# A change to a kernel

A Trainium2 kernel in raw Bass. Each change is traced through the code before it is run; then its result is given, and at the end why.

## The inputs

From the reference program:

~~~python
kernel_name = 'mk_conv_preact_d4_conv_nchw2048_r4_1588b6'
~~~

The reference program's inputs, by name, type and shape:

~~~text
x: float32 [4, 512, 16, 32]
L0_conv_gate_w: float32 [8, 512]
L0_conv_w1: float32 [8, 1024, 512]
L0_conv_w2: float32 [8, 512, 1024]
L0_conv_w3: float32 [8, 1024, 512]
L1_conv_w3: float32 [512, 1, 3]
L1_conv_w7: float32 [512, 1, 7]
L1_conv_w15: float32 [512, 1, 15]
L1_conv_w_mix: float32 [32, 96]
L2_conv_w3: float32 [512, 1, 3]
L2_conv_w7: float32 [512, 1, 7]
L2_conv_w15: float32 [512, 1, 15]
L2_conv_w_mix: float32 [32, 96]
L3_conv_w3: float32 [512, 1, 3]
L3_conv_w7: float32 [512, 1, 7]
L3_conv_w15: float32 [512, 1, 15]
L3_conv_w_mix: float32 [32, 96]
~~~

## The kernel

This version passes the check below. Parts that the changes do not touch are left out, as marked.

~~~python
import concourse.bass as bass
from concourse import mybir
from contextlib import ExitStack
from dataclasses import dataclass
P = 128
BATCH, SEQ, D, F, E = 4, 512, 512, 1024, 8
QUARTERS = SEQ // P
TILES = BATCH * QUARTERS
TOKENS = BATCH * SEQ
TOP_K = 2
KD = D // P
KF = F // P
# ... lines 13 to 15 left out
GROUP_LANES = GROUP // QUARTERS
# ... lines 17 to 22 left out
LAYERS, HEADS, HD = 3, 16, 32
SCALES = (3, 7, 15)
GROUPS = D // HD
COLS = SEQ
SPAN = GROUP_LANES
SPANS = COLS // SPAN
GROUP_SIZE = GROUP * D
PAIR = 2
LEAD = 4
SCALE_AT = (0, (SCALES[0] + 8) * HD, (SCALES[0] + SCALES[1] + 16) * HD)
LAGS = (sum(SCALES) + 8 * len(SCALES)) * HD
CHUNKS_PER_LAYER = GROUPS * HD // P
CHUNKS = 2 * (E - 1)
FILTERS_FREE = 128
ROW_OF_FILTERS = CHUNKS * P // HD * 2 * LAGS + (QUARTERS - 1) * HD
def windows(s):
    return (SCALES[s] + 1) // QUARTERS + 1
# ... lines 40 to 69 left out
HALVES = 6
def same_batches(pair, other):
    return pair is None or other is None or pair == other
# ... lines 73 to 76 left out
    j, pair = PIECES[i]
# ... lines 78 to 93 left out
SHARES = ((1, 0), (2, 0), (1, 1), (2, 1), (4, None), (5, None), (7, None), (3, None), (6, None), (0, None))
SHARE_OF = {(t, pair): max(i for i, (tile, part) in enumerate(SHARES) if tile == t and same_batches(part, pair))
            for t in range(GROUPS // 2) for pair in (0, 1, None)}
def share_first(i):
    tile, pair = SHARES[i]
    return next(n for n, (h, part) in enumerate(LAYER_ORDER) if head_tile(h) == tile and same_batches(part, pair))
def single_free(n):
    _, h, pair = TASKS[n]
    return max((m + 1 for m, (_, head, part) in enumerate(TASKS[:n])
                if SINGLE_SLOT[head] == SINGLE_SLOT[h] and same_batches(part, pair)), default=None)
def slot_free(l, i):
    tile, pair = SHARES[i]
    first = l * LAYER_TASKS + share_first(i)
    return max((n + 1 for n, (_, h, part) in enumerate(TASKS[:first])
                if TILE_SLOT[head_tile(h)] == TILE_SLOT[tile] and same_batches(part, pair)), default=None)
BANKS = 5
SCALED = 2
SQUARES = 6
SQUARE_AT = {**{h: h - 10 for h in range(11, 16)}, **{h: h - 6 for h in range(6, 11)}, **{h: h for h in range(5)}, 5: 0}
REDUCTIONS = ((8, range(11, 16), None), (12, range(6, 11), None), (15, range(0, 3), None),
              (17, range(3, 5), 0), (18, range(5, 6), 0), (20, range(3, 5), 1), (21, range(5, 6), 1))
PARTS = len(REDUCTIONS)
# ... lines 116 to 123 stand in the diff
STORES = ((9, 11, 16, range(BATCH)), (13, 6, 11, range(BATCH)), (19, 0, 6, range(PAIR)),
          (19, 0, 3, range(PAIR, BATCH)), (22, 3, 6, range(PAIR, BATCH)))
def build(nc, x, gate_wT, w13T, w2T, taps, mixT, out):
    f32, f32r, i32, u32 = mybir.dt.float32, mybir.dt.float32r, mybir.dt.int32, mybir.dt.uint32
    ALU, ACT, AX = mybir.AluOpType, mybir.ActivationFunctionType, mybir.AxisListType
    acc = nc.dram_tensor("acc", [TOKENS + P, D], f32).ap()
    filters = nc.dram_tensor("filters", [QUARTERS, HD, ROW_OF_FILTERS], f32).ap()
    with ExitStack() as ctx:
        def sb(name, shape, dt=f32):
            return ctx.enter_context(nc.sbuf_tensor(name, shape, dt))
        def sem(name):
            return ctx.enter_context(nc.semaphore(name))
        ident = sb("ident", [P, P])
        group_mean = sb("group_mean", [P, P])
        whole = sb("whole", [P, P])
        y_row = sb("y_row", [P, D])
        to_row = sb("to_row", [P, 1 + COLUMNS], i32)
        put = sb("put", [P, 1], i32)
        row_value = sb("row_value", [P, 1 + COLUMNS])
        table = sb("table", [1, E + PAIR], i32)
        lasting = Lasting(ident, group_mean, whole, y_row, to_row, put, row_value, table, sem("filters_out"), sem("down_done"), sem("w13_ok"), sem("w2_ok"), sem("added"), sem("sp_passed"), sem("pair_end_ok"))
# ... lines 145 to 148 left out
class Lasting:
    ident: object
    group_mean: object
# ... lines 152 to 169 left out
def experts_part(nc, block, lasting_ctx, x, gate_wT, w13T, w2T, acc, taps, mixT, filters, lasting):
    f32, f32r, i32, u32 = mybir.dt.float32, mybir.dt.float32r, mybir.dt.int32, mybir.dt.uint32
    ALU, ACT, AX = mybir.AluOpType, mybir.ActivationFunctionType, mybir.AxisListType
    ident, group_mean, y_row, to_row, put, row_value, table = (
        lasting.ident, lasting.group_mean, lasting.y_row, lasting.to_row, lasting.put, lasting.row_value, lasting.table)
    filters_out, down_done, w13_ok, w2_ok, added, sp_passed = (
        lasting.filters_out, lasting.down_done, lasting.w13_ok, lasting.w2_ok, lasting.added, lasting.sp_passed)
    x_rows = x.rearrange("b (p q) h w -> b p q (h w)", q=QUARTERS)
    normal = nc.dram_tensor("normal", [TOKENS, D], f32).ap()
    normal_rows = normal.rearrange("(b p q) n -> b p q n", b=BATCH, q=QUARTERS)
    with ExitStack() as ctx:
# ... lines 181 to 189 left out
        rows = sb("rows", [P, TILES, D])
        w13_raw = sb("w13_raw", [P, KD, 2, F])
        w2_raw = sb("w2_raw", [P, KF, D])
        w2_hi = sb("w2_hi", [P, KF, D], f32r)
        w2_lo = sb("w2_lo", [P, KF, D], f32r)
# ... lines 195 to 197 left out
        block_row = sb("block_row", [P, D])
# ... lines 199 to 202 left out
        gate_sb = sb("gate_sb", [P, KD, HD])
# ... lines 204 to 210 left out
        mix_sb = late_rows[:, mix_at:mix_at + CHUNKS * 3 * HD].rearrange("p (c s d) -> p c s d", c=CHUNKS, s=3)
# ... lines 212 to 222 left out
        bn = sb("bn", [P, BATCH, QUARTERS, 6])
# ... lines 224 to 246 left out
        pair_over = sb("pair_over", [1, PAIR, TILES])
        pair_end = sb("pair_end", [1, PAIR])
# ... lines 249 to 264 left out
        stat_ps = sem("stat_ps")
# ... lines 266 to 311 left out
        def by_group(q):
            return filters[q, :, q * HD:q * HD + CHUNKS * P // HD * 2 * LAGS].rearrange("r (a n) -> r a n", n=2 * LAGS)
        def columns_of(half):
            return slice(half * F // 2, (half + 1) * F // 2)
        def chunks_of(half):
            return slice(half * HALF, (half + 1) * HALF)
        def pairs_of(quarter):
            return slice(quarter * KF // W2_UNITS, (quarter + 1) * KF // W2_UNITS)
# ... lines 320 to 322 left out
        def load_w2(eng, e, half):
            k = slice(half * KF // 2, (half + 1) * KF // 2)
# ... lines 325 to 338 left out
        def _(sp):
            for b in range(BATCH):
                sp.dma_start(rows[:, b * QUARTERS:(b + 1) * QUARTERS, 0:D], x_rows[b]).then_inc(x_in[b], 16)
            for k in range(KD):
                load_w13(sp, 0, k)
            for b in range(BATCH):
                sp.wait_ge(normed, b + 1)
                sp.dma_start(normal_rows[b], rows[:, b * QUARTERS:(b + 1) * QUARTERS, 0:D]).then_inc(normal_out, 16)
# ... lines 347 to 353 left out
            with sp.Fori(1, E) as e:
# ... lines 355 to 363 left out
                for i in range(2):
                    wait_apart(sp, filter_ok, e * 2 + (i - 1), sp_passed)
                    for q in range(QUARTERS):
                        sp.dma_start(by_group(q)[:, bass.ds(e * 8 + (4 * i - 8), P // HD)],
                                     filter_sb[:, i].rearrange("p s n -> p (s n)")).then_inc(filters_out, 16)
        @block.gpsimd
        def _(pool):
# ... lines 371 to 379 left out
            step(nc.gpsimd.memset(group_mean[:, :], 1.0 / GROUP_LANES))
            blocks = group_mean[:, :].rearrange("p (a c) -> p a c", c=GROUP_LANES)
# ... lines 382 to 395 left out
            step(nc.gpsimd.iota(ids[:, :].rearrange("p (b q) -> p b q", q=QUARTERS),
                                pattern=[[SEQ, BATCH], [1, QUARTERS]], base=1, channel_multiplier=QUARTERS,
# ... lines 398 to 413 left out
            def fetch_rows(g):
                at = slice(g, g + 1) if isinstance(g, int) else bass.ds(g, 1)
# ... lines 416 to 448 left out
        def _(act):
# ... lines 450 to 530 left out
            for i in range(2):
                nc.scalar.activation(filter_sb[:, i, 1].rearrange("p (a d) -> p a d", d=HD),
                                     lasting.whole[:, None, 0:HD].to_broadcast([P, LAGS // HD, HD]), ACT.Copy, scale=0.0).then_inc(filter_zero, 1)
# ... lines 534 to 538 left out
        def _(dve):
# ... lines 540 to 549 left out
            def lane_sums(b, quarters):
                dve.wait_ge(x_in[b], 16)
                for q in quarters:
                    count(nc.vector.bn_stats(bn[:, b, q, :], rows[:, b * QUARTERS + q, 0:D]))
# ... lines 554 to 556 left out
            def deviation(b):
                dve.wait_ge(stat_ps, 2 * b + 1)
                step(nc.vector.tensor_copy(gmv[:, b, :], up_ps[:, 0, 2 * b:2 * b + 2]))
                step(nc.vector.tensor_scalar(dev[:, b, 0:1], mv[:, b, 0:1], gmv[:, b, 0:1], None, ALU.subtract))
                nc.vector.tensor_tensor(dev[:, b, 1:2], dev[:, b, 0:1], dev[:, b, 0:1], ALU.mult).then_inc(centred, 1)
            def variance(b):
                dve.wait_ge(stat_ps, 2 * b + 2)
                nc.vector.tensor_scalar(rstd[:, b, 0:1], up_ps[:, 1, b:b + 1], gmv[:, b, 1:2], EPS, ALU.add, ALU.add).then_inc(rooted, 1)
            def normalise(b):
                dve.wait_ge(rooted, 2 * b + 2)
                step(nc.vector.reciprocal(rstd[:, b, 2:3], rstd[:, b, 1:2]))
                r = rows[:, b * QUARTERS:(b + 1) * QUARTERS, 0:D]
                nc.vector.tensor_scalar(r, r, gmv[:, b, 0:1], rstd[:, b, 2:3], ALU.subtract, ALU.mult).then_inc(normed, 1)
            dve.sem_inc(filters_out, FILTERS_FREE)
            early, late = range(QUARTERS // 2), range(QUARTERS // 2, QUARTERS)
            dve.wait_ge(consts, 1)
            nc.vector.tensor_reduce(pick_expert[:, :], ident[:, :].rearrange("p (k e) -> p e k", k=KD)[:, 0:E, :], axis=AX.X, op=ALU.add).then_inc(pick_expert_ok, 1)
            lane_sums(0, early)
            lane_sums(0, late)
            lane_averages(0)
            lane_sums(1, early)
            deviation(0)
            lane_sums(1, late)
            lane_averages(1)
            for b in range(2, BATCH):
                variance(b - 2)
                lane_sums(b, early)
                deviation(b - 1)
                normalise(b - 2)
                lane_sums(b, late)
# ... lines 587 to 593 left out
            def pick(source, top, which, onehot, t):
# ... lines 595 to 597 left out
                step(nc.vector.tensor_tensor(score[:, t, :], eq[:, t, :], rev[:, None, :].to_broadcast(bc), ALU.mult))
                step(nc.vector.tensor_reduce(best[:, which, t], score[:, t, :], axis=AX.X, op=ALU.max))
                step(nc.vector.tensor_tensor(onehot[:, t], score[:, t, :], best[:, which, t, None].to_broadcast(bc), ALU.is_equal))
            for first_batch, end_batch in ((0, BATCH - 1), (BATCH - 1, BATCH)):
                dve.wait_ge(logits, end_batch)
                t = slice(first_batch * QUARTERS, end_batch * QUARTERS)
                lg = logits_bank(first_batch)[:, 0:TILES * E].rearrange("p (i e) -> p i e", e=E)
                pick(lg, 0, 6, pick1, t)
                step(nc.vector.scalar_tensor_tensor(lg2[:, t, :], pick1[:, t, :], LOW, lg[:, t], ALU.mult, ALU.add))
                pick(lg2, 1, 7, pick2, t)
                nc.vector.tensor_tensor(mask[:, t, :], pick1[:, t, :], pick2[:, t, :], ALU.add).then_inc(mask_ready, 1)
            nc.vector.tensor_tensor(best[:, 2, :], best[:, 1, :], best[:, 0, :], ALU.subtract).then_inc(gap_ready, 1)
            def weigh_picks():
# ... lines 611 to 613 left out
                step(nc.vector.tensor_tensor(pick_weight[:, 1, :], best[:, 3, :], best[:, 5, :], ALU.mult))
                step(nc.vector.tensor_copy(pick_weight[:, 0, :], best[:, 5, :]))
                step(nc.vector.tensor_copy(weight_part[:, 0], pick_weight[:, :, :]))
                count(nc.vector.tensor_tensor(weight_part[:, 1], pick_weight[:, :, :], weight_part[:, 0].bitcast(f32), ALU.subtract))
            dve.wait_ge(ranks, 2)
            step(nc.vector.tensor_copy(totals[:, :, :], hT_ps[:, 4, :].rearrange("p (i e) -> p e i", e=E)))
            step(nc.vector.tensor_tensor_scan(running[:, :, :].rearrange("p e i -> p (e i)"),
                                              restart[:, :, :].rearrange("p e i -> p (e i)"),
                                              totals[:, :, :].rearrange("p e i -> p (e i)"), 0.0, ALU.mult, ALU.add))
# ... lines 623 to 625 left out
            step(nc.vector.tensor_tensor_scan(nblocks[:, 1, :], ones[:, 0:E], nblocks[:, 0, :], 0.0, ALU.mult, ALU.add))
            step(nc.vector.tensor_tensor(nblocks[:, 2, :], nblocks[:, 1, :], nblocks[:, 0, :], ALU.subtract))
            nc.vector.tensor_scalar(table[0:1, 0:E], nblocks[0:1, 1, :], 1.0, None, ALU.subtract).then_inc(table_ready, 1)
            for b in range(PAIR):
                end = (b + 1) * QUARTERS
                count(nc.vector.tensor_scalar(pair_over[0:1, b, :], thresholds[0:1, :], running[0:1, E - 1, end - 1:end], None, ALU.is_lt))
            step(nc.vector.tensor_scalar(nblocks[:, 3, :], nblocks[:, 2, :], float(P), None, ALU.mult))
            step(nc.vector.tensor_tensor(running[:, :, :], running[:, :, :], nblocks[:, 3, :, None].to_broadcast([P, E, TILES]), ALU.add))
            step(nc.vector.tensor_tensor(slot[:, :, :], running[:, :, :].rearrange("p e i -> p i e"),
                                         hT_ps[:, 0, :].rearrange("p (i e) -> p i e", e=E), ALU.subtract))
            step(nc.vector.tensor_tensor(both_slots, slot[:, None, :, :].to_broadcast([P, TOP_K, TILES, E]), both_picks, ALU.mult))
# ... lines 637 to 640 left out
            step(nc.vector.tensor_tensor(slot_base[:, :, :], best[:, 6:8, :], slot_low[:, :, :], ALU.subtract))
            wide = [P, TILES, COLUMNS]
            dve.wait_ge(normal_out, 16 * BATCH)
            for j in range(TOP_K):
# ... lines 645 to 649 left out
                nc.vector.tensor_tensor(id_block[:, j], at_block[:, j], ids[:, :, None].to_broadcast(wide),
                                        ALU.mult).then_inc(id_block_ok, 1)
            def expand_weights():
                flush()
                for j in range(TOP_K):
                    for v in range(PARTS_OF_WEIGHT):
                        nc.vector.tensor_tensor(weight_block[:, j, :, v, :], at_block[:, j],
                                                weight_part[:, v, j, :, None].bitcast(f32).to_broadcast(wide),
                                                ALU.mult).then_inc(weight_block_ok, 1)
# ... lines 659 to 663 left out
            def take_targets():
                step(nc.vector.tensor_scalar(no_row[:, :], row_id[:, :], 0.0, None, ALU.is_equal))
                step(nc.vector.tensor_scalar(no_row[:, :], no_row[:, :], pad_id[:, :], None, ALU.mult))
                count(nc.vector.scalar_tensor_tensor(to_row[:, 1:1 + COLUMNS], row_id[:, :], -1.0, no_row[:, :], ALU.add, ALU.add))
            def take_pair_end():
                step(nc.vector.tensor_reduce(pair_end[0:1, :], pair_over[0:1, :, :], axis=AX.X, op=ALU.add))
                step(nc.vector.tensor_scalar(pair_end[0:1, :], pair_end[0:1, :], nblocks[0:1, 2, E - 1:E], None, ALU.add))
                nc.vector.tensor_scalar(table[0:1, E:E + PAIR], pair_end[0:1, :], 1.0, 16.0, ALU.add, ALU.mult).then_inc(pair_end_ok, 1)
# ... lines 672 to 676 left out
            def split_w13(e, half, chunks=range(KD)):
                for k in chunks:
                    dve.wait_ge(w13_hi_ok, e * W13_UNITS + (half * KD + k + 1))
                    nc.vector.tensor_tensor(w13_lo[:, k, :, columns_of(half)], w13_raw[:, k, :, columns_of(half)],
                                            w13_hi[:, k, :, columns_of(half)].bitcast(f32), ALU.subtract).then_inc(w13_ok, 1)
            def split_w2(e, quarters):
                for q in quarters:
                    dve.wait_ge(w2_hi_ok, e * W2_UNITS + (q + 1))
                    nc.vector.tensor_tensor(w2_lo[:, pairs_of(q)], w2_raw[:, pairs_of(q)], w2_hi[:, pairs_of(q)].bitcast(f32),
                                            ALU.subtract).then_inc(w2_ok, 1)
            def after_first(e, g0):
# ... lines 688 to 692 left out
                for i in range(2):
                    c = bass.ds(e * 2 + (i - 2), 1)
                    tap = 0
                    for s, k in enumerate(SCALES):
                        at = SCALE_AT[s] + (QUARTERS - 1) * HD
                        last = nc.vector.tensor_tensor(
                            filter_sb[:, i, 1, at:at + k * HD].rearrange("p (k d) -> p k d", d=HD),
                            taps_sb[:, c, tap:tap + k].rearrange("p o k -> p (o k)")[:, :, None].to_broadcast([P, k, HD]),
                            mix_sb[:, c, s, :].to_broadcast([P, k, HD]), ALU.mult)
                        tap += k
                    last.then_inc(product_ok, 1)
                for i in range(2):
                    dve.wait_ge(filter_hi_ok, e * 2 + (i - 1))
                    nc.vector.tensor_tensor(filter_sb[:, i, 1].bitcast(f32r), filter_sb[:, i, 1], filter_sb[:, i, 0],
                                            ALU.subtract).then_inc(filter_ok, 1)
            def xT_low(g):
                dve.wait_ge(xT_hi_ok, g + 1)
                nc.vector.tensor_tensor(xT_lo[:, :, :].rearrange("p a n -> p (a n)"), xT_ps[:, :],
                                        xT_hi[:, :, :].rearrange("p a n -> p (a n)").bitcast(f32), ALU.subtract).then_inc(xT_ok, 1)
            def hT_low(g, half):
                dve.wait_ge(hT_hi_ok, 2 * g + (half + 1))
                nc.vector.tensor_tensor(hT_lo[:, chunks_of(half), :], hT_ps[:, chunks_of(half), :],
                                        hT_hi[:, chunks_of(half), :].bitcast(f32), ALU.subtract).then_inc(hT_ok, 1)
            def hide(g, half):
# ... lines 717 to 719 left out
                nc.vector.tensor_tensor(hidden[:, columns_of(half)], silu[:, columns_of(half)], up_ps[:, half, :],
                                        ALU.mult).then_inc(hidden_ok, 1)
# ... lines 722 to 748 left out
        def _(pe):
# ... lines 750 to 755 left out
            def group_means(b):
                pe.wait_ge(averaged, b + 1)
                nc.tensor.matmul(up_ps[:, 0, 2 * b:2 * b + 2], group_mean[:, :], mv[:, b, :], start=True, stop=True).then_inc(stat_ps, 1)
            def group_deviation(b):
                pe.wait_ge(centred, b + 1)
                nc.tensor.matmul(up_ps[:, 1, b:b + 1], group_mean[:, :], dev[:, b, 1:2], start=True, stop=True).then_inc(stat_ps, 1)
            def transpose_batch(b, chunks):
                pe.wait_ge(normed, b + 1)
                for k in chunks:
                    if b:
                        pe.wait_ge(gxT_sb, KD * (b - 1) + k + 1)
                    for q in range(QUARTERS):
                        last = nc.tensor.transpose(gate_banks[k][:, q * P:(q + 1) * P],
                                                   rows[:, b * QUARTERS + q, k * P:(k + 1) * P], ident[:, :])
                    last.then_inc(gxT_ps, 1)
            def gate_product(b, chunks):
                if b and 0 in chunks:
                    pe.wait_ge(logits_T_ok, b)
                for k in chunks:
                    pe.wait_ge(gxT_sb, KD * b + k + 1)
                    last = nc.tensor.matmul(xT_ps[k * HD:(k + 1) * HD, :], gate_sb[:, k, :], gate_xT[:, b % 2, k, :], start=True, stop=True)
                if KD - 1 in chunks:
                    last.then_inc(gate_done, 1)
            def transpose_logits(b):
                pe.wait_ge(logits_T_ok, b + 1)
                pe.wait_ge(pick_expert_ok, 1)
                for q in range(QUARTERS):
                    i = b * QUARTERS + q
# ... lines 784 to 824 left out
            def up_chunk(e, g, half, k):
                pe.wait_ge(w13_ok, e * W13_UNITS + (half * KD + k + 1))
                for a, b in ((xT_hi, w13_hi), (xT_hi, w13_lo), (xT_lo, w13_hi)):
                    for t, o in ((0, gate_ps), (1, up_ps)):
                        last = nc.tensor.matmul(o[:, half, :], a[:, k, :], b[:, k, t, columns_of(half)],
                                                start=(k == 0 and a is xT_hi and b is w13_hi),
                                                stop=(k == KD - 1 and a is xT_lo))
# ... lines 832 to 837 left out
            def down_high(e, g, half):
                pe.wait_ge(hT_hi_ok, 2 * g + (half + 1))
                for k in range(half * HALF, (half + 1) * HALF):
                    if k % 2 == 0:
                        pe.wait_ge(w2_ok, e * W2_UNITS + (k // 2 + 1))
                    for b in (w2_hi, w2_lo):
                        nc.tensor.matmul(y_ps[:, :], hT_hi[:, k, :], b[:, k, :], start=(k == 0 and b is w2_hi), stop=False)
# ... lines 845 to 877 left out
def conv_part(nc, block, lasting_ctx, acc, out, filters, lasting):
    f32, f32r = mybir.dt.float32, mybir.dt.float32r
    ALU, ACT, AX = mybir.AluOpType, mybir.ActivationFunctionType, mybir.AxisListType
    ident, group_mean, whole, filters_out, table = lasting.ident, lasting.group_mean, lasting.whole, lasting.filters_out, lasting.table
    acc_rows = acc[0:TOKENS, :].rearrange("(b p q) n -> b p q n", p=P, q=QUARTERS)
    out_rows = out.rearrange("b (p q) h w -> b p q (h w)", q=QUARTERS)
    phase_rows = filters.rearrange("q r n -> (q r) n")
    begin = (QUARTERS - 1) * HD
    filter_rows = phase_rows[:, begin:begin + CHUNKS * P // HD * 2 * LAGS].rearrange("p (j n) -> p j n", n=LAGS)
    with ExitStack() as ctx:
# ... lines 888 to 893 left out
        split = sb("split", [P, GROUPS, 2, PAIR, LEAD + P, PAIR], f32r)
        stream = sb("stream", [P, GROUPS, COLS])
        rowed = sb("rowed", [P, BATCH, QUARTERS, D])
        ring = sb("ring", [P, RING * 2 * P], f32r)
        shared = sb("shared", [P, SLOTS, 2, PAIR, LEAD + P, PAIR], f32r)
        single = sb("single", [P, SINGLES, PAIR, LEAD + P, PAIR], f32r)
        scaled = [sb(f"scaled{i}", [P, COLS]) for i in range(SCALED)]
        squares = rowed[:, 0:PAIR].rearrange("p b q n -> p (b q) n")[:, 0:SQUARES]
# ... lines 902 to 907 left out
        bn = sb("bn_c", [P, PAIR, QUARTERS, 6])
        lane = sb("lane", [P, PAIR, 2])
        lane_group = sb("lane_group", [P, BATCH, 2])
        lane_dev = sb("lane_dev", [P, PAIR])
        lane_dev2 = sb("lane_dev2", [P, PAIR])
        lane_var = sb("lane_var", [P, PAIR])
        lane_std = sb("lane_std", [P, PAIR])
        lane_rstd = sb("lane_rstd", [P, BATCH])
        stat_ps = ps("stat_ps", [P, 2, 2, SPANS])
# ... lines 917 to 920 left out
        ring_in = [sem(f"ring_in{h}") for h in range(HEADS)]
        shared_ok = sem("shared_ok")
        single_ok = sem("single_ok")
        lane_step = sem("lane_step")
        lane_stat = sem("lane_stat")
        lane_root = sem("lane_root")
        spread = sem("spread")
        first_ok = sem("first_ok")
# ... lines 929 to 944 left out
        def columns(pair):
            return slice(0, COLS) if pair is None else slice(pair * COLS // 2, (pair + 1) * COLS // 2)
        def spans(pair):
            return slice(0, SPANS) if pair is None else slice(pair * SPANS // 2, (pair + 1) * SPANS // 2)
        def batches(pair):
            return range(BATCH) if pair is None else range(PAIR * pair, PAIR * (pair + 1))
        def over_spans(t, pair):
            n = SPANS if pair is None else SPANS // 2
# ... lines 953 to 955 left out
        def split_of(j, part, pair):
            if pair is None:
                return split[:, j, part, :, LEAD:LEAD + P, :].rearrange("p a n c -> p a c n")
            return split[:, j, part, pair, LEAD:LEAD + P, :].rearrange("p n c -> p c n")
        def by_batch(t, pair):
            if pair is None:
                return t.rearrange("p (a c n) -> p a c n", a=PAIR, n=P)
            return t.rearrange("p (c n) -> p c n", n=P)
        def by_token(t, pair):
            if pair is None:
                return t.rearrange("p (a n c) -> p a c n", a=PAIR, n=P)
            return t.rearrange("p (n c) -> p c n", n=P)
        def moving(t, pair, back):
            if pair is None:
# ... lines 970 to 972 left out
        def _(sp):
            def load_rows(b):
                sp.dma_start(rowed[:, b], acc_rows[b]).then_inc(rows_in[b], 16)
            def load_filters(i):
                l, h = HEAD_SEQUENCE[i]
                if RING_AFTER[i] is not None:
# ... lines 979 to 996 left out
            sp.wait_ge(filters_out, FILTERS_FREE + 16 * QUARTERS * CHUNKS)
# ... lines 998 to 1001 left out
            for b in range(PAIR):
# ... lines 1003 to 1006 left out
            sp.wait_ge(rows_in[PAIR - 1], 16)
# ... lines 1008 to 1014 left out
            for tasks, first, end, bs in STORES:
                sp.wait_ge(placed, tasks)
                for b in bs:
                    sp.dma_start(out_rows[b, :, :, first * HD:end * HD], rowed[:, b, :, first * HD:end * HD]).then_inc(stored, 16)
# ... lines 1019 to 1021 left out
        def _(pool):
            def both_parts(t, pair):
                if pair is None:
                    return t[:, :, :, LEAD:LEAD + P, :].rearrange("p v a n c -> p v a (n c)")
                return t[:, :, pair, LEAD:LEAD + P, :].rearrange("p v n c -> p v (n c)")
            def share(l, i):
# ... lines 1028 to 1032 left out
                if slot_free(l, i) is not None:
# ... lines 1034 to 1037 left out
            def tail(n):
# ... lines 1039 to 1043 left out
                if single_free(n) is not None:
# ... lines 1045 to 1060 left out
        def _(act):
            def lane_roots(pair):
                act.wait_ge(lane_step, LANE_STEPS * pair + LANE_VARIANCE)
                nc.scalar.activation(lane_std[:, :], lane_var[:, :], ACT.Sqrt).then_inc(lane_root, 1)
            def take_stream(i):
                j, pair = PIECES[i]
                act.wait_ge(turned, i + 1)
                nc.scalar.activation(stream[:, j, columns(pair)], turn_ps[i % 2][:, columns(pair)], ACT.Copy).then_inc(streamed, 1)
# ... lines 1069 to 1075 left out
            def square(n):
# ... lines 1077 to 1080 left out
                nc.scalar.activation(squares[:, SQUARE_AT[h], columns(pair)], stream[:, h, columns(pair)], ACT.Square).then_inc(squared, 1)
# ... lines 1082 to 1084 left out
            def place(n):
# ... lines 1086 to 1088 left out
                for b in batches(pair):
                    last = nc.scalar.activation(rowed[:, b, :, h * HD:(h + 1) * HD],
                                                turn_ps[k % 2][:, b * P:(b + 1) * P].rearrange("p (q d) -> p q d", d=HD),
                                                ACT.Identity, bias=lane_group[:, b, 0:1])
# ... lines 1093 to 1095 left out
            for i in range(HALVES):
                if i + 1 < HALVES and i != 2:
# ... lines 1098 to 1102 left out
            take_stream(HALVES)
            for i in range(HALVES, len(PIECES)):
                if i + 1 < len(PIECES):
                    take_stream(i + 1)
                high(0, i)
            for l in range(1, LAYERS):
                base = (l - 1) * LAYER_TASKS
                for k in range(TAIL + 3):
                    square(base + k)
                root(l, 0)
                for i in range(2):
                    high(l, i)
                square(base + TAIL + 3)
                high(l, 2)
                square(base + TAIL + 4)
                square(base + TAIL + 5)
                high(l, 3)
                high(l, 4)
                root(l, 1)
                for i in range(5, len(PIECES)):
                    high(l, i)
            for n in range((LAYERS - 1) * LAYER_TASKS, LAYERS * LAYER_TASKS):
                place(n)
        @block.vector
        def _(dve):
            def lane_sums(b):
# ... lines 1129 to 1153 stand in the diff
                dve.wait_ge(spread, pair + 1)
                nc.vector.tensor_copy(rstd[:, spans(pair)], stat_ps[:, 0, 1, spans(pair)]).then_inc(stat_step, 1)
                dve.wait_ge(stat_step, pair + 1)
            def norm_first(i):
                j, pair = PIECES[i]
                dve.wait_ge(streamed, i + 1)
                if i >= SCALED:
                    dve.wait_ge(high_ok, i - SCALED + 1)
                    dve.wait_ge(low_ok, i - SCALED + 1)
                nc.vector.tensor_tensor(by_span(scaled[i % SCALED][:, columns(pair)]), by_span(stream[:, j, columns(pair)]),
                                        over_spans(rstd, pair), ALU.mult).then_inc(normed, 1)
            def norm(l, i):
                j, pair = PIECES[i]
                n = l * len(PIECES) + i
                x = by_span(stream[:, j, columns(pair)])
                t = by_span(scaled[n % SCALED][:, columns(pair)])
                dve.wait_ge(low_ok, n - SCALED + 1)
                dve.wait_ge(high_ok, n - SCALED + 1)
                nc.vector.tensor_tensor(t, x, over_spans(mean, pair), ALU.subtract).then_inc(centred, 1)
                dve.wait_ge(centred, n - len(PIECES) + 1)
                nc.vector.tensor_tensor(t, t, over_spans(rstd, pair), ALU.mult).then_inc(normed, 1)
            def low(l, i):
# ... lines 1176 to 1180 left out
                nc.vector.tensor_tensor(split_of(j, 1, pair), by_batch(scaled[n % SCALED][:, columns(pair)], pair),
                                        split_of(j, 0, pair).bitcast(f32), ALU.subtract).then_inc(low_ok, 1)
            def add(n):
# ... lines 1184 to 1187 left out
                x = by_batch(stream[:, h, columns(pair)], pair)
                nc.vector.tensor_tensor(x, x, by_token(head_ps[n % BANKS][:, columns(pair)], pair), ALU.add).then_inc(summed, 1)
            def reduce(r, last_task, heads, pair):
# ... lines 1191 to 1194 left out
                nc.vector.tensor_reduce(into[:, 0, spans(pair)],
                                        stream[:, heads.start:heads.stop, columns(pair)].rearrange("p n (g f) -> p g n f", f=SPAN),
                                        axis=AX.XY, op=ALU.add).then_inc(reduced, 1)
                dve.wait_ge(squared, last_task + 1)
                first = SQUARE_AT[heads.start]
                nc.vector.tensor_reduce(into[:, 1, spans(pair)],
                                        squares[:, first:first + len(heads), columns(pair)].rearrange("p n (g f) -> p g n f", f=SPAN),
                                        axis=AX.XY, op=ALU.add).then_inc(reduced, 1)
            def stats_begin(l, pair):
                at = STAT_FIRST + STAT_STEPS * (2 * (l - 1) + pair)
                dve.wait_ge(totalled, PARTS * (l - 1) + PART_END[pair])
                g = spans(pair)
                nc.vector.tensor_copy(mean[:, g], stat_ps[:, 0, 0, g]).then_inc(stat_step, 1)
                dve.wait_ge(stat_step, at + 1)
                nc.vector.tensor_tensor(msq[:, g], mean[:, g], mean[:, g], ALU.mult).then_inc(stat_step, 1)
                dve.wait_ge(stat_step, at + 2)
                nc.vector.tensor_tensor(var[:, g], stat_ps[:, 0, 1, g], msq[:, g], ALU.subtract).then_inc(stat_step, 1)
                dve.wait_ge(stat_step, at + 3)
                nc.vector.tensor_scalar(var[:, g], var[:, g], 0.0, EPS, ALU.max, ALU.add).then_inc(stat_step, 1)
            def stats_end(l, pair):
                at = STAT_FIRST + STAT_STEPS * (2 * (l - 1) + pair)
                dve.wait_ge(rooted, 2 * (l - 1) + pair + 1)
                g = spans(pair)
                nc.vector.reciprocal(rstd[:, g], std[:, g]).then_inc(stat_step, 1)
# ... lines 1219 to 1230 stand in the diff
                if i + 1 < HALVES and i != 2:
                    norm_first(i + 1)
                low(0, i)
# ... lines 1234 to 1242 stand in the diff
            for i in range(HALVES, len(PIECES)):
# ... lines 1244 to 1249 stand in the diff
            for l in range(1, LAYERS):
                base = (l - 1) * LAYER_TASKS
                part = PARTS * (l - 1)
                for k in range(EARLY, TAIL):
                    add(base + k)
                    for r, (end, heads, pair) in enumerate(REDUCTIONS):
                        if end == k:
                            reduce(part + r, base + k, heads, pair)
                add(base + TAIL)
                add(base + TAIL + 1)
                reduce(part + 3, base + TAIL + 1, range(3, 5), 0)
                add(base + TAIL + 2)
                reduce(part + 4, base + TAIL + 2, range(5, 6), 0)
                add(base + TAIL + 3)
                stats_begin(l, 0)
                stats_end(l, 0)
                norm(l, 0)
                norm(l, 1)
                low(l, 0)
                add(base + TAIL + 4)
                norm(l, 2)
                low(l, 1)
                reduce(part + 5, base + TAIL + 4, range(3, 5), 1)
                low(l, 2)
                add(base + TAIL + 5)
                reduce(part + 6, base + TAIL + 5, range(5, 6), 1)
                norm(l, 3)
                norm(l, 4)
                low(l, 3)
                stats_begin(l, 1)
                norm(l, 5)
                low(l, 4)
                stats_end(l, 1)
                low(l, 5)
                norm(l, 6)
                for i in range(6, len(PIECES)):
                    if i + 1 < len(PIECES):
                        norm(l, i + 1)
                    low(l, i)
                    if i in EARLY_AT:
                        for k in EARLY_AT[i]:
                            add(base + LAYER_TASKS + k)
            base = (LAYERS - 1) * LAYER_TASKS
            for k in range(EARLY, LAYER_TASKS):
# ... lines 1294 to 1303 stand in the diff
            def spread_lanes(pair):
                pe.wait_ge(lane_step, LANE_STEPS * (pair + 1))
                for b in batches(pair):
                    at = slice(b * P // SPAN, (b + 1) * P // SPAN)
                    ins = nc.tensor.matmul(stat_ps[:, 0, 1, at], lane_rstd[:, b:b + 1].to_broadcast([P, P]), ident[:, 0:P:SPAN], start=True, stop=True)
                ins.then_inc(spread, 1)
            def turn(i):
# ... lines 1311 to 1317 stand in the diff
            def unturn(n):
                l, h, pair = TASKS[n]
                k = n - (LAYERS - 1) * LAYER_TASKS
                pe.wait_ge(summed, n + 1)
                if k >= 2:
                    pe.wait_ge(placed, k - 1)
                for b in batches(pair):
                    last = nc.tensor.transpose(turn_ps[k % 2][:, b * P:(b + 1) * P], stream[:, h, b * P:(b + 1) * P], ident[:, :])
                last.then_inc(unturned, 1)
            def total(l, part):
                end, heads, pair = REDUCTIONS[part]
                r = PARTS * (l - 1) + part
                pe.wait_ge(reduced, 2 * (r + 1))
                if part == PART_END[0]:
                    pe.wait_ge(stat_step, STAT_FIRST + STAT_STEPS * 2 * (l - 1) + STAT_VARIANCE - 1)
                if part == 0:
                    pe.wait_ge(stat_step, STAT_FIRST + STAT_STEPS * 2 * (l - 1))
                nc.tensor.matmul(stat_ps[:, 0, :, spans(pair)], whole[:, :], partial[r % 2][:, :, spans(pair)],
                                 start=(part == 0), stop=(part == PARTS - 1), skip_group_check=True).then_inc(totalled, 1)
            def head(n):
                l, h, pair = TASKS[n]
                i = HEAD_SEQUENCE.index((l, h))
# ... lines 1340 to 1345 left out
                if pair is None:
                    place = place.rearrange("p (a n) -> p a n", a=PAIR)
# ... lines 1348 to 1362 left out
                        nc.tensor.matmul(place, kernel_hi, x_lo, start=False, stop=False)
                    at += count
                between(n, 3)
                a = head_parts(h)[head_shared(h)[0]][2]
                kernel_hi, kernel_lo = (ring[:, (2 * at + part) * P:(2 * at + part + 1) * P] for part in range(2))
                x_hi, x_lo = (moving(shared[:, TILE_SLOT[head_tile(h)], part], pair, a) for part in range(2))
                pe.wait_ge(shared_ok, 2 * (l * len(SHARES) + SHARE_OF[head_tile(h), pair] + 1))
                nc.tensor.matmul(place, kernel_hi, x_hi, start=False, stop=False)
                nc.tensor.matmul(place, kernel_lo, x_hi, start=False, stop=False)
                nc.tensor.matmul(place, kernel_hi, x_lo, start=False, stop=False)
                at += 1
                a = head_parts(h)[head_single(h)][2]
                kernel_hi, kernel_lo = (ring[:, (2 * at + part) * P:(2 * at + part + 1) * P] for part in range(2))
                x_both = moving(single[:, SINGLE_SLOT[h]], pair, a)
                pe.wait_ge(single_ok, 2 * (n + 1))
                nc.tensor.matmul(place, kernel_hi, x_both, start=False, stop=False)
                last = nc.tensor.matmul(place, kernel_lo, x_both, start=False, stop=True)
                last.then_inc(head_done, 1)
            def between(n, u):
                l, k = divmod(n, LAYER_TASKS)
                if l == 0 and k == 0 and u < 3:
                    turn(2 + u)
# ... lines 1385 to 1392 stand in the diff
                    for i in TURNS[k, u]:
                        turn(i)
                if l < LAYERS - 1:
                    for part, task, unit in ((0, 11, 1), (1, 15, 1), (2, 18, 2), (3, 19, 1), (4, 19, 3)):
                        if (k, u) == (task, unit):
                            total(l + 1, part)
                if l and k == 0 and u >= 2:
                    total(l, 3 + u)
                if l == LAYERS - 1:
                    if u == 1 and k >= 12:
                        unturn(n - 2)
                    elif 7 <= k < 12 and u < 3:
                        unturn(n - k + 2 * (k - 7) + u - 1)
            def first_turns(pair):
                turn(HALVES * pair)
                spread_lanes(pair)
# ... lines 1409 to 1415 stand in the diff
                for k in range(LAYER_TASKS):
                    head(l * LAYER_TASKS + k)
                    if l == 0 and k == 2:
                        first_turns(1)
            for m in (2, 1):
                unturn(LAYERS * LAYER_TASKS - m)
_OUT = (BATCH, SEQ, 16, 32)
def kernel(**inputs):
    import numpy as np
    import concourse.bacc as bacc
    from concourse.bass_utils import run_bass_kernel_spmd
    a = {k: np.asarray(v) for k, v in inputs.items()}
    w1, w3, w2 = a["L0_conv_w1"], a["L0_conv_w3"], a["L0_conv_w2"]
    w13T = np.stack([w.transpose(0, 2, 1).reshape(E, KD, P, F) for w in (w1, w3)], axis=3)
    w2T = w2.transpose(0, 2, 1).reshape(E, KF, P, D).transpose(0, 2, 1, 3)
    gate_wT = np.zeros((P, KD, HD), np.float32)
    gate_wT[:, :, 0:E] = a["L0_conv_gate_w"].T.reshape(KD, P, E).transpose(1, 0, 2)
    taps = np.zeros((P, CHUNKS, sum(SCALES)), np.float32)
    mixT = np.zeros((P, CHUNKS, len(SCALES), HD), np.float32)
    for l in range(LAYERS):
        mix = a[f"L{l + 1}_conv_w_mix"]
        for j in range(GROUPS):
            c, lanes = l * CHUNKS_PER_LAYER + j // 4, slice(j % 4, P, P // HD)
            for s, k in enumerate(SCALES):
                m = (GROUPS * s + j) % 3
                begin = sum(SCALES[:s])
                taps[lanes, c, begin:begin + k] = a[f"L{l + 1}_conv_w{k}"][j * HD:(j + 1) * HD, 0, ::-1]
                mixT[lanes, c, s, :] = mix[:, m * HD:(m + 1) * HD].T
# ... lines 1444 to 1450 left out
~~~

## The check

Each version is built for the chip and then run in the instruction-level simulator with its race detector on. The run must end, and the outputs must be finite and agree with the reference within bounds. A version can fail by a data race, a semaphore race, a deadlock, NaN or inf, wrong values, a read of memory that it has not written, or a refusal by the build. The simulator fills memory that was never written with NaN and refuses most reads of bytes that still belong to an earlier tile. The race detector takes semaphore waits and drains, with what follows from them, as order. Queue order serves between TensorE's matmuls and transposes, except in the row-tile case below; on another engine it does not order a compute instruction's write after an earlier compute instruction's read, whatever the distance. It also counts as data races, when nothing orders them, two engines on one PSUM bank and 32-partition quadrant, reads included; two matmuls from different row tiles of one tiling mode into one bank and quadrant; and two Pool instructions in which different Q7 cores both read or both write the same 16 partitions, the cores being counted from each operand's start partition. A wait on an engine's compute instruction covers its earlier compute instructions. Most reads of SBUF or PSUM bytes last written under another tensor's name are refused, padding included.

## Change 1, to the kernel above

~~~diff
--- before.py
+++ after.py
@@ -116,8 +116,8 @@
 PART_END = (5, 7)
 SQUARE_AFTER = {h: parts for hs, parts in (((6, 11, 12, 13, 14, 15), 0), ((7, 8, 9, 10), 1), ((0, 1, 2, 3, 4), 2), ((5,), 3))
                 for h in hs}
-LANE_SUMMED, LANE_BEGUN, LANE_MEANS = (5, 13, 23, 28), (5, 13, 28, 31), (1, 2, 5, 5)
-LANE_CENTRED, LANE_VARIANCE, LANE_STEPS = 16, 17, 18
+LANE_SUMS, LANE_SUMMED, LANE_CENTRED, LANE_VARIANCE, LANE_STEPS = 5, 10, 13, 14, 15
+FIRST_OF_PAIR, FIRST_OF_ALL = (PAIR, 3 * PAIR), 4 * PAIR
 STAT_FIRST, STAT_VARIANCE, STAT_STEPS = 2, 4, 5
 TURNS = {(3, 1): (9,), (3, 2): (10, 11), (4, 1): (12, 13), (4, 2): (14, 15), (5, 1): (16,), (5, 2): (17, 18),
          (6, 1): (19,), (6, 2): (20, 21)}
@@ -1129,25 +1129,28 @@
                 dve.wait_ge(rows_in[b], 16)
                 for q in range(QUARTERS):
                     nc.vector.bn_stats(bn[:, b % PAIR, q, :], rowed[:, b, q, :]).then_inc(lane_step, 1)
-                dve.wait_ge(lane_step, LANE_SUMMED[b] - 1)
+                dve.wait_ge(lane_step, LANE_STEPS * (b // PAIR) + LANE_SUMS * (b % PAIR) + QUARTERS)
                 nc.vector.bn_aggr(lane[:, b % PAIR, :], bn[:, b % PAIR, :, :].rearrange("p q s -> p (q s)")).then_inc(lane_step, 1)
-            def lane_centre(b):
-                n = b % PAIR
-                dve.wait_ge(lane_stat, LANE_MEANS[b])
-                nc.vector.tensor_copy(lane_group[:, b, :], stat_ps[:, 0, 0, 2 * n:2 * n + 2]).then_inc(lane_step, 1)
-                dve.wait_ge(lane_step, LANE_BEGUN[b] + 1)
-                nc.vector.tensor_tensor(lane_dev[:, n:n + 1], lane[:, n, 0:1], lane_group[:, b, 0:1], ALU.subtract).then_inc(lane_step, 1)
-                dve.wait_ge(lane_step, LANE_BEGUN[b] + 2)
-                nc.vector.tensor_tensor(lane_dev2[:, n:n + 1], lane_dev[:, n:n + 1], lane_dev[:, n:n + 1], ALU.mult).then_inc(lane_step, 1)
-                if b == 0:
+            def lane_begin(pair):
+                of = slice(PAIR * pair, PAIR * (pair + 1))
+                dve.wait_ge(lane_stat, 2 * pair + 1)
+                nc.vector.tensor_copy(lane_group[:, of, :].rearrange("p b s -> p (b s)"), stat_ps[:, 0, 0, 0:2 * PAIR]).then_inc(lane_step, 1)
+                dve.wait_ge(lane_step, LANE_STEPS * pair + LANE_SUMMED + 1)
+                nc.vector.tensor_tensor(lane_dev[:, :], lane[:, :, 0], lane_group[:, of, 0], ALU.subtract).then_inc(lane_step, 1)
+                dve.wait_ge(lane_step, LANE_STEPS * pair + LANE_SUMMED + 2)
+                nc.vector.tensor_tensor(lane_dev2[:, :], lane_dev[:, :], lane_dev[:, :], ALU.mult).then_inc(lane_step, 1)
+            def lane_centre(b, half):
+                heads = slice(half * HEADS // 2, (half + 1) * HEADS // 2)
+                if b == 0 and half == 0:
                     dve.wait_ge(filters_out, FILTERS_FREE + 16 * QUARTERS * CHUNKS)
-                nc.vector.tensor_scalar(stream[:, :, b * P:(b + 1) * P].rearrange("p j (q d) -> p j q d", d=HD),
-                                        rowed[:, b].rearrange("p q (j d) -> p j q d", d=HD),
+                nc.vector.tensor_scalar(stream[:, heads, b * P:(b + 1) * P].rearrange("p j (q d) -> p j q d", d=HD),
+                                        rowed[:, b, :, half * D // 2:(half + 1) * D // 2].rearrange("p q (j d) -> p j q d", d=HD),
                                         lane_group[:, b, 0:1], None, ALU.subtract).then_inc(first_ok, 1)
-            def lane_scale(pair):
-                dve.wait_ge(lane_stat, (PAIR + 1) * (pair + 1))
+            def lane_variance(pair):
+                dve.wait_ge(lane_stat, 2 * pair + 2)
                 nc.vector.scalar_tensor_tensor(lane_var[:, :], stat_ps[:, 1, 0, 0:PAIR], EPS, lane_group[:, PAIR * pair:PAIR * (pair + 1), 1],
                                                ALU.add, ALU.add).then_inc(lane_step, 1)
+            def lane_scale(pair):
                 dve.wait_ge(lane_root, pair + 1)
                 nc.vector.reciprocal(lane_rstd[:, PAIR * pair:PAIR * (pair + 1)], lane_std[:, :]).then_inc(lane_step, 1)
             def take_spread(pair):
@@ -1219,12 +1222,14 @@
                 dve.wait_ge(stat_step, at + STAT_STEPS)
             lane_sums(0)
             nc.vector.memset(split[:, :, :, :, 0:LEAD, :].rearrange("p j v a n c -> p (j v a) (n c)").bitcast(f32), 0.0).then_inc(split_zeroed, 1)
-            lane_centre(0)
+            lane_sums(1)
+            lane_begin(0)
+            lane_centre(0, 0)
+            lane_variance(0)
+            lane_centre(1, 0)
+            lane_scale(0)
             nc.vector.memset(shared[:, :, :, :, 0:LEAD, :].rearrange("p j v a n c -> p (j v a) (n c)").bitcast(f32), 0.0).then_inc(split_zeroed, 1)
             nc.vector.memset(single[:, :, :, 0:LEAD, :].rearrange("p j a n c -> p (j a) (n c)").bitcast(f32), 0.0).then_inc(split_zeroed, 1)
-            lane_sums(1)
-            lane_centre(1)
-            lane_scale(0)
             take_spread(0)
             norm_first(0)
             for i in range(HALVES):
@@ -1234,9 +1239,14 @@
                 if i == 2:
                     norm_first(i + 1)
                     lane_sums(PAIR)
+                if i == 4:
+                    lane_centre(0, 1)
+                    lane_centre(1, 1)
             lane_sums(PAIR + 1)
-            lane_centre(PAIR)
-            lane_centre(PAIR + 1)
+            lane_begin(1)
+            lane_centre(PAIR, 0)
+            lane_variance(1)
+            lane_centre(PAIR + 1, 0)
             lane_scale(1)
             take_spread(1)
             norm_first(HALVES)
@@ -1244,6 +1254,9 @@
                 if i + 1 < len(PIECES):
                     norm_first(i + 1)
                 low(0, i)
+                if i == HALVES + 2:
+                    lane_centre(PAIR, 1)
+                    lane_centre(PAIR + 1, 1)
                 if i in EARLY_AT:
                     for k in EARLY_AT[i]:
                         add(k)
@@ -1294,10 +1307,9 @@
                 add(base + k)
         @block.tensor
         def _(pe):
-            def lane_means(b):
-                pe.wait_ge(lane_step, LANE_SUMMED[b])
-                n = b % PAIR
-                nc.tensor.matmul(stat_ps[:, 0, 0, 2 * n:2 * n + 2], group_mean[:, :], lane[:, n, :], start=True, stop=True).then_inc(lane_stat, 1)
+            def lane_means(pair):
+                pe.wait_ge(lane_step, LANE_STEPS * pair + LANE_SUMMED)
+                nc.tensor.matmul(stat_ps[:, 0, 0, 0:2 * PAIR], group_mean[:, :], lane[:, :, :].rearrange("p b s -> p (b s)"), start=True, stop=True).then_inc(lane_stat, 1)
             def lane_deviations(pair):
                 pe.wait_ge(lane_step, LANE_STEPS * pair + LANE_CENTRED)
                 nc.tensor.matmul(stat_ps[:, 1, 0, 0:PAIR], group_mean[:, :], lane_dev2[:, :], start=True, stop=True).then_inc(lane_stat, 1)
@@ -1311,7 +1323,7 @@
                 j, pair = PIECES[i]
                 if i >= 2:
                     pe.wait_ge(streamed, i - 1)
-                pe.wait_ge(first_ok, BATCH if pair is None else PAIR * (pair + 1))
+                pe.wait_ge(first_ok, FIRST_OF_ALL if pair is None else FIRST_OF_PAIR[pair])
                 for b in batches(pair):
                     last = nc.tensor.transpose(turn_ps[i % 2][:, b * P:(b + 1) * P], stream[:, j, b * P:(b + 1) * P], ident[:, :])
                 last.then_inc(turned, 1)
@@ -1385,8 +1397,7 @@
                     if u == 2:
                         turn(HALVES - 1)
                 if l == 0 and k == 2 and u == 1:
-                    lane_means(PAIR)
-                    lane_means(PAIR + 1)
+                    lane_means(1)
                 if l == 0 and k == 2 and u == 2:
                     lane_deviations(1)
                 if l == 0 and 3 <= k < 7 and u < 3:
@@ -1409,7 +1420,6 @@
                 for i in range(1, 3):
                     turn(HALVES * pair + i)
             lane_means(0)
-            lane_means(1)
             lane_deviations(0)
             first_turns(0)
             for l in range(LAYERS):
~~~

### Trace

1. Hunks.
- Constants: LANE_BEGUN and LANE_MEANS go. LANE_SUMS=5, SUMMED=10, CENTRED=13, VARIANCE=14, STEPS=15, FIRST_OF_PAIR=(2,6), FIRST_OF_ALL=8.
- lane_sums: new wait value on `lane_step`.
- lane_centre(b) becomes lane_begin(pair) (lane_group, lane_dev, lane_dev2), lane_centre(b, half) (stream, rowed, `first_ok`) and lane_variance(pair), split from lane_scale.
- Vector prologue: new order; the shared and single memsets now follow lane_scale(0).
- Loops: centre half 1 at i==4 and at i==8; pair 1 prologue regrouped.
- PE: lane_means(pair) is one matmul into stat_ps[:,0,0,0:4]; turn has new `first_ok` values; three callers change.

2. Count `lane_step` by hand. Batch 0: four bn_stats give 4, the wait is 0+0+4, bn_aggr gives 5. Batch 1: 9, wait 5+4=9, aggr 10. lane_begin(0): copy 11, wait 11; subtract 12, wait 12; mult 13. Variance 14, reciprocal 15. Pair 1: batch 2 waits 15+4=19, aggr 20; batch 3 waits 15+5+4=24, aggr 25; begin 26, 27, 28; variance 29; reciprocal 30. PE waits 10/25 for means, 13/28 for deviations, 15/30 for spread; ACT waits 14/29. All agree, and only Vector increments it.

3. `lane_stat`: means(0) 1, deviations(0) 2, means(1) 3, deviations(1) 4. lane_begin waits 1 and 3, lane_variance waits 2 and 4. The values match.

4. Can the new prologue lock? Vector: sums(0), memset, sums(1), begin(0) waits for PE means(0), which needs 10: reached. Centre(0,0), variance(0) needs deviations(0), which needs 13: reached. Centre(1,0) makes `first_ok` 2. lane_scale(0) waits `lane_root` 1, and ACT's root needs 14. Should ACT's omitted order put take_stream(0) ahead of the root, turn(0) needs only `first_ok` 2, already issued before lane_scale, and turn(0) precedes spread_lanes(0) on PE. No cycle either way. The moved memsets keep the order split, shared, single on `split_zeroed`; their consumers need normed data, which comes after take_spread(0).

5. `first_ok` order: centre(0,0)=1, (1,0)=2, (0,1)=3, (1,1)=4, (2,0)=5, (3,0)=6, (2,1)=7, (3,1)=8. Pair 0 turns wait 2, pair 1 turns wait 6, whole turns wait 8. Do the paired pieces have j below 8? PIECES is left out. TURNS ends at 21, so there are 22 pieces: six paired heads and ten whole. The host code uses m=(GROUPS*s+j)%3, so head h takes groups 3h..3h+2 modulo 16. SHARES pairs only tiles 1 and 2, groups 2..5. Heads whose double tile is one of those are 11 (1,2,3), 6 (2,3,4), 12 (4,5,6) and 1 (3,4,5). The groups are 1..6, exactly six, all in half 0 (heads 0..7). REDUCTIONS fits: tasks 0..8 hold three split heads and three whole ones. So turns on counts 2 and 6 read only centred columns, as far as the printed lines reach.

6. Late half 1, pair 0. At i==4 Vector writes stream heads 8..15, columns 0..255. Any add to such a head is issued in the second loop, or later, so it follows. Whole pieces are turned only after 8.

7. Late half 1, pair 1, at i==8. turn(12) sits in between(4,1) and waits 8. To get there Vector needs norm_first(9), so streamed 10, so turn(9), from between(3,1), which waits streamed 8. turn(9) is before task 4. Would EARLY_AT at i=6 or 7 (left out) hold an add that needs task 4? Task 4 needs pair 1 pieces not yet lowered there, so it would already lock in the passing version. Before i==8 only adds of earlier heads can occur, and those do not depend on turn(12).

8. Vector reaching lane_sums(3): i=5 needs streamed 6, and turn(5) is in between(0,2). PE stops at between(2,1) in lane_means(1) until 25, which needs nothing later from PE. lane_deviations(1) follows at (2,2) with 28, which needs only lane_begin(1). turn(6) needs 6, from centre(3,0), which waits for nothing beyond `lane_stat` 4. This closes.

9. rowed is aliased: squares is rowed[:,0:PAIR]. centre(0,1) and centre(1,1) now read rowed 0 and 1 later. The first square by ACT squares a stream head after its add, and those adds come on Vector after i==4; square's own waits are left out, but it needs that sum. A wait on an add covers the earlier centre reads. Batches 2 and 3 lie outside squares; place writes them in the last layer only.

10. stat_ps bank. means(0) writes, copy reads after `lane_stat` 1; deviations write after 13, past the copy; variance reads after 2; spread writes after 15, past variance; take_spread reads after `spread`. means(1) waits 25, which covers take_spread(0). In pair 1, 28, 4 and 30 do the same. start=True clears bits of the bank but not data, and every one of these matmuls is a single group.

11. Reuse on Vector. bn[:,0] is rewritten after aggr(0) (step 5, later wait 9); bn[:,1] after step 10 (wait 11). lane's read at step 12 is covered by waits to 12 and by 19 before the next aggr; PE's read is covered by `lane_stat` 1. lane_dev's read at 13 is covered by 19. lane_dev2's PE read is covered by 2. lane_var's ACT read is covered by `lane_root` 1; lane_std's Vector read by ACT's 29. lane_centre reads lane_group from step 11 after wait 11, or in pair 1 from step 26 after 26. The Trainium skill's DVE page warns that a same-engine read-after-write needs a semaphore; these waits supply it.

12. Start of conv_part: sums(1) now precedes the `filters_out` wait. It writes bn_c and lane, whose batch 0 columns were already written that early, and reads rowed[:,1] after rows_in[1]. lane_group and lane_dev were early too. stream is first written in centre(0,0), after the wait. lane_var, shared and single follow it. The omitted placement of bn_c's other columns is not visible.

13. Shapes. lane [P,2,2] flattens to [P,4], the output is [P,4]. lane[:,:,0] and lane_group[:,of,0] are [P,2]. Centre: [P,8,4,32] on both sides; the rowed slice of 256 columns gives j=8, matching heads half*8 onward. Operands are fp32, all legal.

14. Weighing: every count agrees and no cycle appears. The riskiest access is the turn of a paired piece on `first_ok` 2 or 6, closed by SHARES limiting paired tiles to 1 and 2, with groups 1..6. Omitted PIECES and early memory placement leave some doubt. The forecast is that it passes.

Verdict before the run: it passes the check (chance of passing: 87 in 100).

### Result

The version passed the check. It also gave the right result on a Trainium2 chip.

## Why change 1 passed

A near version failed with a data race:

~~~text
PsumBankConflict: PSUM bank conflict (core 0): PE WRITE(stat_ps) and the earlier DVE READ(stat_ps) both use PSUM bank 0, partitions 0-31, and nothing orders them: the earlier instruction is DVE instruction #454 and engine PE is only synchronized with DVE instructions through #453.
Prior Instruction I-3495 : DVE TensorCopy wait:S[lane_stat]>=1 out=[dt.float32@lane_group_set:[[8, 128], [1, 2]]] in=[dt.float32@stat_ps_set:[[512, 128], [1, 2]]]  update:S[lane_step]++1
[cut]
~~~

From that version to this one (the hunks that bear on the fault; 4 others are left out):

~~~diff
--- before.py
+++ after.py
@@ -117,6 +117,6 @@
 SQUARE_AFTER = {h: parts for hs, parts in (((6, 11, 12, 13, 14, 15), 0), ((7, 8, 9, 10), 1), ((0, 1, 2, 3, 4), 2), ((5,), 3))
                 for h in hs}
-LANE_SUMMED, LANE_BEGUN, LANE_MEANS = (5, 10, 23, 28), (10, 13, 28, 31), (1, 2, 5, 5)
-LANE_CENTRED, LANE_VARIANCE, LANE_STEPS = 16, 17, 18
+LANE_SUMS, LANE_SUMMED, LANE_CENTRED, LANE_VARIANCE, LANE_STEPS = 5, 10, 13, 14, 15
+FIRST_OF_PAIR, FIRST_OF_ALL = (PAIR, 3 * PAIR), 4 * PAIR
 STAT_FIRST, STAT_VARIANCE, STAT_STEPS = 2, 4, 5
 TURNS = {(3, 1): (9,), (3, 2): (10, 11), (4, 1): (12, 13), (4, 2): (14, 15), (5, 1): (16,), (5, 2): (17, 18),
@@ -1130,23 +1130,26 @@
                 for q in range(QUARTERS):
                     nc.vector.bn_stats(bn[:, b % PAIR, q, :], rowed[:, b, q, :]).then_inc(lane_step, 1)
-                dve.wait_ge(lane_step, LANE_SUMMED[b] - 1)
+                dve.wait_ge(lane_step, LANE_STEPS * (b // PAIR) + LANE_SUMS * (b % PAIR) + QUARTERS)
                 nc.vector.bn_aggr(lane[:, b % PAIR, :], bn[:, b % PAIR, :, :].rearrange("p q s -> p (q s)")).then_inc(lane_step, 1)
-            def lane_centre(b):
-                n = b % PAIR
-                dve.wait_ge(lane_stat, LANE_MEANS[b])
-                nc.vector.tensor_copy(lane_group[:, b, :], stat_ps[:, 0, 0, 2 * n:2 * n + 2]).then_inc(lane_step, 1)
-                dve.wait_ge(lane_step, LANE_BEGUN[b] + 1)
-                nc.vector.tensor_tensor(lane_dev[:, n:n + 1], lane[:, n, 0:1], lane_group[:, b, 0:1], ALU.subtract).then_inc(lane_step, 1)
-                dve.wait_ge(lane_step, LANE_BEGUN[b] + 2)
-                nc.vector.tensor_tensor(lane_dev2[:, n:n + 1], lane_dev[:, n:n + 1], lane_dev[:, n:n + 1], ALU.mult).then_inc(lane_step, 1)
-                if b == 0:
+            def lane_begin(pair):
+                of = slice(PAIR * pair, PAIR * (pair + 1))
+                dve.wait_ge(lane_stat, 2 * pair + 1)
+                nc.vector.tensor_copy(lane_group[:, of, :].rearrange("p b s -> p (b s)"), stat_ps[:, 0, 0, 0:2 * PAIR]).then_inc(lane_step, 1)
+                dve.wait_ge(lane_step, LANE_STEPS * pair + LANE_SUMMED + 1)
+                nc.vector.tensor_tensor(lane_dev[:, :], lane[:, :, 0], lane_group[:, of, 0], ALU.subtract).then_inc(lane_step, 1)
+                dve.wait_ge(lane_step, LANE_STEPS * pair + LANE_SUMMED + 2)
+                nc.vector.tensor_tensor(lane_dev2[:, :], lane_dev[:, :], lane_dev[:, :], ALU.mult).then_inc(lane_step, 1)
+            def lane_centre(b, half):
+                heads = slice(half * HEADS // 2, (half + 1) * HEADS // 2)
+                if b == 0 and half == 0:
                     dve.wait_ge(filters_out, FILTERS_FREE + 16 * QUARTERS * CHUNKS)
-                nc.vector.tensor_scalar(stream[:, :, b * P:(b + 1) * P].rearrange("p j (q d) -> p j q d", d=HD),
-                                        rowed[:, b].rearrange("p q (j d) -> p j q d", d=HD),
+                nc.vector.tensor_scalar(stream[:, heads, b * P:(b + 1) * P].rearrange("p j (q d) -> p j q d", d=HD),
+                                        rowed[:, b, :, half * D // 2:(half + 1) * D // 2].rearrange("p q (j d) -> p j q d", d=HD),
                                         lane_group[:, b, 0:1], None, ALU.subtract).then_inc(first_ok, 1)
-            def lane_scale(pair):
-                dve.wait_ge(lane_stat, (PAIR + 1) * (pair + 1))
+            def lane_variance(pair):
+                dve.wait_ge(lane_stat, 2 * pair + 2)
                 nc.vector.scalar_tensor_tensor(lane_var[:, :], stat_ps[:, 1, 0, 0:PAIR], EPS, lane_group[:, PAIR * pair:PAIR * (pair + 1), 1],
                                                ALU.add, ALU.add).then_inc(lane_step, 1)
+            def lane_scale(pair):
                 dve.wait_ge(lane_root, pair + 1)
                 nc.vector.reciprocal(lane_rstd[:, PAIR * pair:PAIR * (pair + 1)], lane_std[:, :]).then_inc(lane_step, 1)
@@ -1221,9 +1224,11 @@
             nc.vector.memset(split[:, :, :, :, 0:LEAD, :].rearrange("p j v a n c -> p (j v a) (n c)").bitcast(f32), 0.0).then_inc(split_zeroed, 1)
             lane_sums(1)
-            lane_centre(0)
+            lane_begin(0)
+            lane_centre(0, 0)
+            lane_variance(0)
+            lane_centre(1, 0)
+            lane_scale(0)
             nc.vector.memset(shared[:, :, :, :, 0:LEAD, :].rearrange("p j v a n c -> p (j v a) (n c)").bitcast(f32), 0.0).then_inc(split_zeroed, 1)
             nc.vector.memset(single[:, :, :, 0:LEAD, :].rearrange("p j a n c -> p (j a) (n c)").bitcast(f32), 0.0).then_inc(split_zeroed, 1)
-            lane_centre(1)
-            lane_scale(0)
             take_spread(0)
             norm_first(0)
@@ -1295,8 +1308,7 @@
         @block.tensor
         def _(pe):
-            def lane_means(b):
-                pe.wait_ge(lane_step, LANE_SUMMED[b])
-                n = b % PAIR
-                nc.tensor.matmul(stat_ps[:, 0, 0, 2 * n:2 * n + 2], group_mean[:, :], lane[:, n, :], start=True, stop=True).then_inc(lane_stat, 1)
+            def lane_means(pair):
+                pe.wait_ge(lane_step, LANE_STEPS * pair + LANE_SUMMED)
+                nc.tensor.matmul(stat_ps[:, 0, 0, 0:2 * PAIR], group_mean[:, :], lane[:, :, :].rearrange("p b s -> p (b s)"), start=True, stop=True).then_inc(lane_stat, 1)
             def lane_deviations(pair):
                 pe.wait_ge(lane_step, LANE_STEPS * pair + LANE_CENTRED)
@@ -1410,5 +1421,4 @@
                     turn(HALVES * pair + i)
             lane_means(0)
-            lane_means(1)
             lane_deviations(0)
             first_turns(0)
~~~

The easiest place to break was the `stat_ps` bank, once `lane_sums(1)` moved ahead of the first copy.

In the near version, `LANE_SUMMED` was `(5, 10, 23, 28)`. PE's second means matmul therefore waited only for `lane_step` 10, the `bn_aggr` of batch 1. The copy of batch 0's means raises the count to 11, so nothing ordered it before that matmul. The message shows this: the read is DVE #454, a TensorCopy with `wait:S[lane_stat]>=1`, and PE is synchronized only through #453. The part shown does not name the PE instruction, but synchronization only through #453, just before the copy, fits `lane_means(1)` and its wait for 10; `lane_deviations(0)` waited for 16, past the copy. The two touch different columns, but the check and the skill's PSUM page both go by bank and 32-partition quadrant.

The kernel before the change was protected by order: `lane_centre(0)` preceded `lane_sums(1)`, so PE's wait for 13 in `lane_means(1)` covered the copy at 6.

This version has one matmul for both batches, `stat_ps[:, 0, 0, 0:2 * PAIR]`, after 10. `lane_begin(0)` copies all four columns at 11. PE's next write is `lane_deviations(0)`, which waits for `LANE_CENTRED` = 13. In pair 1, means wait for 25, the copy is 26 and deviations wait for 28.

The trace in hindsight. Step 10 decided it: "deviations write after 13, past the copy", with the copy at 11 as step 2 counted. The near version lacked such an ordering between the copy and PE's next write to the bank, its second means matmul.

Step 5 inferred the paired pieces from `SHARES` and the host code because `PIECES` is left out. Step 7 rested on the left-out `EARLY_AT`, step 4 on ACT's left-out lines, step 9 on left-out waits in `square`, and step 12 on unseen memory placement. The pass settles these doubts for this version under the check: no lock, no race on the late halves, no conflict in the early writes. The chip run separately showed the right result.

To carry over. When statistics work is reordered around a shared PSUM bank, check that each PE wait count covers the last Vector read of that bank and quadrant, even in other columns, and not only the data that the matmul consumes.
